# A change to a kernel

A Trainium2 kernel in raw Bass. Each change is traced through the code before it is run; then its result is given, and at the end why.

## The kernel

This version passes the check below. Parts that the changes do not touch are left out, as marked.

~~~python
import concourse.bass as bass
from concourse import mybir
from contextlib import ExitStack
F32 = mybir.dt.float32
F32R = mybir.dt.float32r
BF16 = mybir.dt.bfloat16
U8 = mybir.dt.uint8
ALU = mybir.AluOpType
ACT = mybir.ActivationFunctionType
P = 128
B, N, D = 32, 256, 384
NT = N // P
DC = D // P
HALVES = B // 2
EPS = 1e-5
GAT_HEADS, GAT_DIM = 12, 32
HEADS, HEAD_DIM = 6, 64
# ... lines 18 to 22 left out
def at(per_unit, half, u, n):
    return half * (2 * per_unit) + (u * per_unit + n + START)
def start(eng, *sems):
    for s in sems:
        eng.sem_inc(s, START)
def f32(ap):
    return ap.bitcast(F32)
def every_slot(eng, first, slot):
    last = first + (HALVES - 1)
# ... lines 32 to 34 left out
        half = first + pair
# ... lines 36 to 39 left out
def behind(cur, prev, heads, j, lag):
    unit, h = (cur, j - lag) if j >= lag else (prev, j - lag + heads)
    return (*unit, h) if unit else None
def held(eng, sem, value, passed):
    eng.wait_ge(sem, value)
    eng.sem_inc(passed, 1)
def product(pe, out, a, b, first=True, last=True):
# ... lines 47 to 54 stand in the diff
        def sem(name):
            return ctx.enter_context(nc.semaphore("g_" + name))
        x_sb = [sb(f"x{p}", [P, NT, D]) for p in range(2)]
        adj_sb = [sb(f"adj{p}", [P, NT, N], U8) for p in range(2)]
        mask = [sb(f"mask{p}", [P, NT, N], BF16) for p in range(2)]
        w_stage = sb("w_stage", [P, 2, DC, D])
# ... lines 61 to 71 stand in the diff
        xt_hi, xt_lo = sb("xt_hi", [P, DC, N], F32R), sb("xt_lo", [P, DC, N], F32R)
# ... lines 73 to 90 stand in the diff
        mv = sb("mv", [P, NT, 2])
        var = sb("var", [P, NT])
        rstd = sb("rstd", [P, NT])
        out_sb = [sb(f"out{p}", [P, NT, D]) for p in range(2)]
        z_ps = [ctx.enter_context(nc.psum_tensor(f"g_z{i}", [P, NT, N], F32)) for i in range(2)]
        pt_ps = [ctx.enter_context(nc.psum_tensor(f"g_pt{i}", [P, NT, N], F32)) for i in range(2)]
        cx_ps = [ctx.enter_context(nc.psum_tensor(f"g_cx{i}", [P, 512], F32)) for i in range(2)]
        pj_ps = [ctx.enter_context(nc.psum_tensor(f"g_pj{i}", [P, 512], F32)) for i in range(2)]
        passed = sem("passed")
        x_loaded = [sem(f"x_loaded{p}") for p in range(2)]
        stored = [sem(f"stored{p}") for p in range(2)]
# ... lines 102 to 132 stand in the diff
            def load(half, u):
                s = half * 2 + u
                sp.dma_start(x_sb[u][:, :, :], x[bass.ds(s, 1), :, :].rearrange("o (t p) d -> p (o t) d", p=P)).then_inc(x_loaded[u], 16)
                sp.dma_start(adj_sb[u][:, :, :], adj[bass.ds(s, 1), :, :].rearrange("o (t p) d -> p (o t) d", p=P)).then_inc(x_loaded[u], 16)
            def store(half, u):
                held(sp, ln_done, at(NT, half, u, NT), passed)
# ... lines 139 to 172 stand in the diff
                held(pool, aggr, at(NT, half, u, NT), passed)
# ... lines 174 to 228 stand in the diff
            def slot(cur, nxt, prev):
                for j in range(GAT_HEADS):
                    if cur:
# ... lines 232 to 269 stand in the diff
            for m in range(2):
                dve.wait_ge(w_hi_done, m + 1)
                dve.tensor_tensor(w_lo[:, m], w_stage[:, m], f32(w_hi[:, m]), ALU.subtract).then_inc(w_split, 1)
            dve.wait_ge(w_hi_done, 3)
            dve.tensor_tensor(sd_lo[:, :, :], sd_stage[:, :, :], f32(sd_hi[:, :, :]), ALU.subtract).then_inc(w_split, 1)
            def lo_of_step(half, u, k):
                ps = pj_bank(u, k)
# ... lines 277 to 319 stand in the diff
                    dve.bn_aggr(mv[:, t, :], stats[:, t, :]).then_inc(aggr, 1)
            def layer_norm(half, u):
                dve.wait_ge(stored[u], half * 16 + START)
                dve.wait_ge(rstd_done, at(1, half, u, 1))
                for t in range(NT):
                    dve.tensor_scalar(out_sb[u][:, t, :], mix[:, t, :], mv[:, t, 0:1], rstd[:, t:t + 1], ALU.subtract, ALU.mult).then_inc(ln_done, 1)
            def slot(cur, nxt, prev):
                for j in range(GAT_HEADS):
                    if cur:
                        held(dve, lrelu, at(GAT_HEADS, *cur, j + 1), passed)
                        for t in range(NT):
                            last = dve.tensor_tensor_reduce(
# ... lines 332 to 356 stand in the diff
        def _(pe):
            start(pe, pj_made, back_made, scores, transposed, contexts)
# ... lines 359 to 367 stand in the diff
                    for c in range(DC):
                        last = pe.transpose(ps[:, c * P:(c + 1) * P], x_sb[u][:, t, c * P:(c + 1) * P], ident[:, :])
                elif k in (H, H + 1, G, G + 1):
                    m = 0 if k in (H, H + 1) else 1
                    t = k - (H, G)[m]
                    rows = slice(t * P, (t + 1) * P)
                    for c in range(DC):
                        last = product(pe, ps[:, 0:D], (xt_hi[:, c, rows], xt_lo[:, c, rows]), (w_hi[:, m, c, :], w_lo[:, m, c, :]),
                                       first=c == 0, last=c == DC - 1)
                elif k in (TT, TT + 1):
                    t = k - TT
                    for c in range(DC):
                        last = pe.transpose(ps[:, c * P:(c + 1) * P], th[:, t, c * P:(c + 1) * P], ident[:, :])
                else:
                    for c in range(DC):
# ... lines 383 to 398 stand in the diff
                    if cur:
                        half, u = cur
                        if j == 0:
                            pe.wait_ge(pj_read, step(half, u, SD) + 1)
                            pe.wait_ge(mask_ready, at(1, half, u, 1))
                        pe.wait_ge(maxed, at(GAT_HEADS, half, u, j - 1))
                        for t in range(NT):
                            z = z_ps[j % 2][:, t, :]
                            pe.matmul(z, sel_dst[:, j, :], sd[u][:, :], start=True, stop=False)
                            pe.matmul(z, sd[u][:, t * P:(t + 1) * P], sel_src[:, j, :], start=False, stop=False)
                            last = pe.matmul(z, ident_bf[:, :], mask[u][:, t, :], start=False, stop=True)
# ... lines 410 to 437 stand in the diff
def attention_phase(nc, y, adj, w, b_col, b_row, ident_dram):
    STEPS = 7
    Q, K, V, O = range(4)
    with ExitStack() as ctx:
        def sb(name, shape, dt=F32):
            return ctx.enter_context(nc.sbuf_tensor("a_" + name, shape, dt))
        def sem(name):
            return ctx.enter_context(nc.semaphore("a_" + name))
        x_sb = [sb(f"x{p}", [P, NT, D]) for p in range(2)]
        adj_sb = [sb(f"adj{p}", [P, NT, N], U8) for p in range(2)]
        mask = [sb(f"mask{p}", [P, NT, N]) for p in range(2)]
        w_stage = sb("w_stage", [P, 4, DC, D])
# ... lines 450 to 452 left out
        ident = sb("ident", [P, P])
        half_neg = sb("half_neg", [P, NT])
        xt_hi, xt_lo = sb("xt_hi", [P, DC, N], F32R), sb("xt_lo", [P, DC, N], F32R)
# ... lines 456 to 461 left out
        probs = sb("probs", [P, 4, NT, N])
        nmax = sb("nmax", [P, 2, HEADS, NT])
        sums = sb("sums", [P, 2, HEADS, NT])
        recs = sb("recs", [P, 2, HEADS, NT])
        pt_hi, pt_lo = sb("pt_hi", [P, 2, NT, N], F32R), sb("pt_lo", [P, 2, NT, N], F32R)
        ct_hi, ct_lo = sb("ct_hi", [P, DC, N], F32R), sb("ct_lo", [P, DC, N], F32R)
        residual = [sb(f"residual{p}", [P, NT, D]) for p in range(2)]
        mix = sb("mix", [P, NT, D])
# ... lines 470 to 475 left out
        pt_ps = [ctx.enter_context(nc.psum_tensor(f"a_pt{i}", [P, NT, N], F32)) for i in range(2)]
        cx_ps = [ctx.enter_context(nc.psum_tensor(f"a_cx{i}", [P, 512], F32)) for i in range(2)]
        pj_ps = [ctx.enter_context(nc.psum_tensor(f"a_pj{i}", [P, 512], F32)) for i in range(2)]
        passed = sem("passed")
        x_loaded = [sem(f"x_loaded{p}") for p in range(2)]
        stored = [sem(f"stored{p}") for p in range(2)]
        ident_loaded, w_loaded = sem("ident_loaded"), sem("w_loaded")
        half_ready, zeros_ready = sem("half_ready"), sem("zeros_ready")
        w_hi_done, w_split, b_ready = sem("w_hi_done"), sem("w_split"), sem("b_ready")
        mask_ready, x_biased = sem("mask_ready"), sem("x_biased")
        pj_made = sem("pj_made")
        pj_hi = sem("pj_hi")
        pj_read = sem("pj_read")
        back_made, back_read = sem("back_made"), sem("back_read")
        v_hi_done, v_split = sem("v_hi_done"), sem("v_split")
        scores, maxed, exped = sem("scores"), sem("maxed"), sem("exped")
        inverted, normed = sem("inverted"), sem("normed")
        transposed, pt_hi_done, pt_split = sem("transposed"), sem("pt_hi_done"), sem("pt_split")
        contexts, ct_hi_done, ct_split = sem("contexts"), sem("ct_hi_done"), sem("ct_split")
        bn, aggr, var_eps, rstd_done, ln_done = sem("bn"), sem("aggr"), sem("var_eps"), sem("rstd_done"), sem("ln_done")
        X, C, VS = 0, 2, 5
        HI_STEPS = VS
        BACK_AT = VS
        PLAN = {0: X, 2: C + 1, 3: C + 2, 5: VS + 1}
        LATE_PLAN = {0: X + 1, 1: C, 4: VS}
        BACK_PLAN, LATE_BACK_PLAN = {4: 1}, {3: 0}
        T_LAG, C_LAG = 2, 3
        W_DMAS = 3 * 16
        def step(half, u, k):
            return at(STEPS, half, u, k)
        def pj_bank(u, k):
            return pj_ps[(u + 1 + k) % 2]
        def back_bank(u, t):
            return pj_ps[(u + 1 + BACK_AT + t) % 2]
# ... lines 510 to 519 left out
        def _(sp):
            def load(pair, u):
                sp.dma_start(x_sb[u][:, :, :], samples(pair, u)).then_inc(x_loaded[u], 16)
                sp.dma_start(adj_sb[u][:, :, :], adj[bass.ds(pair * 2 + u, 1), :, :].rearrange("o (t p) d -> p (o t) d", p=P)).then_inc(x_loaded[u], 16)
# ... lines 524 to 527 left out
            def store(half, pair, u):
                held(sp, ln_done, at(NT, half, u, NT), passed)
                sp.dma_start(samples(pair, u), out_sb[u][:, :, :]).then_inc(stored[u], 16)
            def load_again(half, u, pair):
                held(sp, x_biased, at(1, half, u, 1), passed)
                load(pair, u)
# ... lines 534 to 569 left out
            def make_mask(half, u):
                held(pool, x_loaded[u], half * 32 + 32, passed)
                pool.tensor_scalar(mask[u][:, :, :], adj_sb[u][:, :, :], -1.0, -NEG * HEAD_DIM ** 0.5, ALU.add, ALU.mult).then_inc(mask_ready, 1)
# ... lines 573 to 606 left out
            def hi_of_step(half, u, k):
                ps = pj_bank(u, k)
                if k >= VS:
                    t = k - VS
                    act.wait_ge(pj_read, step(half, u, k) + 1)
                    src = v[:, t, :].rearrange("p (h two d) -> p h two d", two=2, d=HEAD_DIM)
                    for s in range(2):
                        last = act.activation(v_hi[u][:, t, s::2, s * HEAD_DIM:(s + 1) * HEAD_DIM], src[:, :, s, :], ACT.Identity)
                    last.then_inc(v_hi_done, 1)
                    return
                act.wait_ge(pj_made, step(half, u, k) + 1)
                if k < C:
                    cols = slice((k - X) * P, (k - X + 1) * P)
                    act.activation(xt_hi[:, :, cols], ps[:, 0:D].rearrange("p (c n) -> p c n", c=DC), ACT.Identity).then_inc(pj_hi, 1)
                else:
                    c = k - C
                    for m in (Q, K):
                        last = act.activation(qk_hi[u][:, c, m, :], ps[:, m * N:(m + 1) * N], ACT.Identity, bias=bc[:, m, c:c + 1])
                    last.then_inc(pj_hi, 1)
# ... lines 626 to 681 left out
            def normalise(half, u, h):
                dve.wait_ge(exped, at(HEADS, half, u, h + 1))
                dve.reciprocal(recs[:, u, h, :], sums[:, u, h, :]).then_inc(inverted, 1)
                dve.wait_ge(inverted, at(HEADS, half, u, h + 1))
                for t in range(NT):
                    last = dve.tensor_scalar(probs[:, (HEADS * u + h) % 4, t, :], probs[:, (HEADS * u + h) % 4, t, :], recs[:, u, h, t:t + 1], None, ALU.mult)
                last.then_inc(normed, 1)
# ... lines 689 to 702 left out
            def statistics(half, u):
                for t in range(NT):
                    dve.wait_ge(back_read, at(NT, half, u, t + 1))
                    dve.bn_stats(stats[:, t, :], mix[:, t, :]).then_inc(bn, 1)
                for t in range(NT):
                    held(dve, bn, at(NT, half, u, t + 1), passed)
                    dve.bn_aggr(mv[:, t, :], stats[:, t, :]).then_inc(aggr, 1)
# ... lines 710 to 753 left out
        def _(pe):
            def make_step(half, u, k):
                ps = pj_bank(u, k)
                n = step(half, u, k)
                pe.wait_ge(pj_read, n if k == C else n - 1)
                if k in (BACK_AT, BACK_AT + 1):
                    pe.wait_ge(back_read, at(NT, half, u, k - BACK_AT - 3))
# ... lines 761 to 776 left out
                last.then_inc(pj_made, 1)
            def make_back(half, u, t, nxt):
                if t == 0:
                    pe.wait_ge(ct_split, at(DC, half, u, DC))
                if nxt:
                    pe.wait_ge(pj_read, step(*nxt, BACK_AT - 1 + t))
                else:
                    pe.wait_ge(pj_read, step(half, u, STEPS))
                    pe.wait_ge(back_read, at(NT, half, u, 0))
                rows = slice(t * P, (t + 1) * P)
                for c in range(DC):
                    last = product(pe, back_bank(u, t)[:, 0:D], (ct_hi[:, c, rows], ct_lo[:, c, rows]), (w_hi[:, O, c, :], w_lo[:, O, c, :]),
                                   first=c == 0, last=c == DC - 1)
                last.then_inc(back_made, 1)
            def begin(layer):
                pe.wait_ge(w_split, layer * 4 + 4)
                pe.wait_ge(back_read, layer * (NT * B) + START)
            def slot(cur, nxt, prev):
                for j in range(HEADS):
                    if cur:
                        half, u = cur
                        if j == 0:
                            pe.wait_ge(pj_read, step(half, u, VS))
                        pe.wait_ge(maxed, at(HEADS, half, u, j - 1))
# ... lines 801 to 805 left out
                        last.then_inc(scores, 1)
# ... lines 807 to 810 left out
                    if head := behind(cur, prev, HEADS, j, T_LAG):
                        half, u, h = head
                        i = (HEADS * u + h) % 4
                        pe.wait_ge(normed, at(HEADS, half, u, h + 1))
                        pe.wait_ge(pt_split, at(HEADS, half, u, h - 1))
# ... lines 816 to 819 left out
                    if head := behind(cur, prev, HEADS, j, C_LAG):
                        half, u, h = head
                        c = h // 2
                        pe.wait_ge(pt_split, at(HEADS, half, u, h + 1))
# ... lines 824 to 827 left out
                        for kt in range(NT):
                            last = product(pe, cx_ps[(3 * u + c) % 2][:, 0:N], (v_hi[u][:, kt, h, :], v_lo[u][:, kt, h, :]),
                                           (pt_hi[:, h % 2, kt, :], pt_lo[:, h % 2, kt, :]),
                                           first=h % 2 == 0 and kt == 0, last=h % 2 == 1 and kt == NT - 1)
                        last.then_inc(contexts, 1)
                    if nxt and j in LATE_PLAN:
                        make_step(*nxt, LATE_PLAN[j])
                    if prev and j in LATE_BACK_PLAN:
                        make_back(*prev, LATE_BACK_PLAN[j], nxt)
# ... lines 837 to 844 stand in the diff
    import concourse.bacc as bacc
    from concourse.bass_utils import run_bass_kernel_spmd
    a = {name: np.asarray(value) for name, value in inputs.items()}
    def rows_in(mats):
        return np.ascontiguousarray(np.stack([m.reshape(DC, P, -1) for m in mats]).transpose(2, 0, 1, 3))
    w_heads = a["L0_gnn_W"].transpose(1, 0, 2).reshape(D, D)
    w_sd = np.zeros((D, P), np.float32)
    for h in range(GAT_HEADS):
        rows = slice(h * GAT_DIM, (h + 1) * GAT_DIM)
        for q, name in enumerate(("L0_gnn_w_dst", "L0_gnn_w_dst", "L0_gnn_w_src", "L0_gnn_w_src")):
            w_sd[rows, 32 * q + h] = a[name][h, :, 0]
    sel = np.zeros((P, 2, GAT_HEADS), np.float32)
    for h in range(GAT_HEADS):
        for q in range(4):
            sel[32 * q + h, q // 2, h] = 1.0
    names = [f"L{layer}_gnn_" for layer in range(1, LAYERS + 1)]
    arrays = {
        "x": np.ascontiguousarray(a["x"]),
# ... lines 863 to 875 stand in the diff
    drams = [nc.dram_tensor(n, v.shape, mybir.dt.from_np(v.dtype), kind="ExternalInput").ap() for n, v in arrays.items()]
    y = nc.dram_tensor("y", (B, N, D), F32, kind="ExternalOutput").ap()
    build(nc, *drams, y)
    return run_bass_kernel_spmd(nc, [arrays], core_ids=[0]).results[0]["y"]
~~~

## The check

Each version is built for the chip and then run in the instruction-level simulator with its race detector on. The run must end, and the outputs must be finite and agree with the reference within bounds. A version can fail by a data race, a semaphore race, a deadlock, NaN or inf, wrong values, a read of memory that it has not written, or a refusal by the build. The simulator fills memory that was never written with NaN and refuses most reads of bytes that still belong to an earlier tile.

## Change 1, to the kernel above

~~~diff
--- before.py
+++ after.py
@@ -47,8 +47,9 @@
     pe.matmul(out, a[1], b[0], start=first, stop=False)
     pe.matmul(out, a[0], b[1], start=False, stop=False)
     return pe.matmul(out, a[0], b[0], start=False, stop=last)
-def gat_phase(nc, x, adj, y, w, w_sd, b_col, hb_row, ident_dram, sel_dram):
+def gat_phase(nc, x, adj, y, w, w_sd, b_row, hb_row, ident_dram, sel_dram, fold_dram):
     STEPS = 9
+    GROUPS = GAT_HEADS // 2
     with ExitStack() as ctx:
         def sb(name, shape, dt=F32):
             return ctx.enter_context(nc.sbuf_tensor("g_" + name, shape, dt))
@@ -61,11 +62,12 @@
         w_hi, w_lo = sb("w_hi", [P, 2, DC, D], F32R), sb("w_lo", [P, 2, DC, D], F32R)
         sd_stage = sb("sd_stage", [P, DC, P])
         sd_hi, sd_lo = sb("sd_hi", [P, DC, P], F32R), sb("sd_lo", [P, DC, P], F32R)
-        b_sb = sb("b", [P, 1])
+        b_sb = sb("b", [P, D])
         hb_sb = sb("hb", [P, D])
         ident = sb("ident", [P, P])
         ident_bf = sb("ident_bf", [P, P], BF16)
         sel = sb("sel", [P, 2, GAT_HEADS])
+        fold = sb("fold", [P, 2 * GAT_DIM])
         sel_dst = sb("sel_dst", [P, GAT_HEADS, P], F32R)
         sel_src = sb("sel_src", [P, GAT_HEADS, N], F32R)
         half_neg = sb("half_neg", [P, NT])
@@ -73,18 +75,17 @@
         th = sb("th", [P, NT, D])
         tt_hi, tt_lo = sb("tt_hi", [P, DC, N], F32R), sb("tt_lo", [P, DC, N], F32R)
         sd = [sb(f"sd{p}", [P, N], F32R) for p in range(2)]
-        h_hi = [sb(f"h_hi{p}", [P, NT, GAT_HEADS, P], F32R) for p in range(2)]
-        h_lo = [sb(f"h_lo{p}", [P, NT, GAT_HEADS, P], F32R) for p in range(2)]
+        h_split = [sb(f"h_split{p}", [P, NT, GAT_HEADS, P], F32R) for p in range(2)]
         gate = [sb(f"gate{p}", [P, NT, D]) for p in range(2)]
         v_sb = sb("v", [P, 3, NT, N])
-        probs = sb("probs", [P, 4, NT, N])
+        exps = sb("exps", [P, 4, NT, N])
         nmax = sb("nmax", [P, 2, GAT_HEADS, NT])
         sums = sb("sums", [P, 2, GAT_HEADS, NT])
         recs = sb("recs", [P, 2, GAT_HEADS, NT])
-        pt_hi, pt_lo = sb("pt_hi", [P, 2, NT, N], F32R), sb("pt_lo", [P, 2, NT, N], F32R)
-        ct = sb("ct", [P, DC, N])
-        ce = sb("ce", [P, DC, N])
-        cx = sb("cx", [P, DC, N])
+        pt_hi, pt_lo = sb("pt_hi", [P, 3, NT, N], F32R), sb("pt_lo", [P, 3, NT, N], F32R)
+        ct = [sb(f"ct{p}", [P, GROUPS, N]) for p in range(2)]
+        cx = sb("cx", [P, NT, D])
+        ce = sb("ce", [P, NT, D])
         residual = [sb(f"residual{p}", [P, NT, D]) for p in range(2)]
         mix = sb("mix", [P, NT, D])
         stats = sb("stats", [P, NT, 6])
@@ -102,31 +103,33 @@
         consts_loaded = sem("consts_loaded")
         consts_ready, zeros_ready, half_ready = sem("consts_ready"), sem("zeros_ready"), sem("half_ready")
         w_hi_done, w_split = sem("w_hi_done"), sem("w_split")
-        mask_ready, x_kept = sem("mask_ready"), sem("x_kept")
+        mask_ready, x_share, x_used = sem("mask_ready"), sem("x_share"), sem("x_used")
         pj_made = sem("pj_made")
         pj_hi = sem("pj_hi")
+        hi_copied = sem("hi_copied")
         pj_read = sem("pj_read")
         back_made, back_read = sem("back_made"), sem("back_read")
         scores, lrelu, maxed = sem("scores"), sem("lrelu"), sem("maxed")
-        exped, inverted, normed = sem("exped"), sem("inverted"), sem("normed")
+        exped, inverted = sem("exped"), sem("inverted")
         transposed, pt_hi_done, pt_split = sem("transposed"), sem("pt_hi_done"), sem("pt_split")
-        contexts, ctx_read, ctx_min, ctx_exp, elu_done = (
-            sem("contexts"), sem("ctx_read"), sem("ctx_min"), sem("ctx_exp"), sem("elu_done"))
+        contexts, ctx_read, ctx_bias, ctx_min, ctx_exp, elu_done = (
+            sem("contexts"), sem("ctx_read"), sem("ctx_bias"), sem("ctx_min"), sem("ctx_exp"), sem("elu_done"))
         gate_done = sem("gate_done")
         gated, summed, bn, aggr = sem("gated"), sem("summed"), sem("bn"), sem("aggr")
         var_eps, rstd_done, ln_done = sem("var_eps"), sem("rstd_done"), sem("ln_done")
         X, H, TT, SD, G = 0, 2, 4, 6, 7
-        BACK_AT = TT
-        HI_STEPS = SD + 1
-        PLAN = {0: X, 1: X + 1, 3: H, 4: H + 1, 7: TT, 8: TT + 1, 9: SD, 10: G, 11: G + 1}
-        BACK_PLAN = {5: 0, 6: 1}
-        T_LAG, C_LAG = 2, 3
+        PLAN = {0: X, 1: X + 1, 4: H, 5: H + 1, 6: TT, 7: TT + 1, 8: SD, 9: G, 10: G + 1}
+        BACK_PLAN = {4: 0, 5: 1}
+        BANK = {X: 0, X + 1: 1, H: 2, H + 1: 4, TT: 6, TT + 1: 7, SD: 8, G: 9, G + 1: 10}
+        HI_STEPS = {H: 1, H + 1: 2, SD: 3}
+        COPY_STEPS = {X: 1, X + 1: 2, TT: 3, TT + 1: 4}
+        T_LAG, C_LAG = 2, 4
         def step(half, u, k):
             return at(STEPS, half, u, k)
         def pj_bank(u, k):
-            return pj_ps[(u + 1 + k) % 2]
-        def back_bank(u, t):
-            return pj_ps[(u + 1 + BACK_AT + t) % 2]
+            return pj_ps[(u + 1 + BANK[k]) % 2]
+        def back_bank(u):
+            return pj_ps[u % 2]
         block = ctx.enter_context(nc.Block())
         @block.sync
         def _(sp):
@@ -139,34 +142,36 @@
                 sp.dma_start(y[bass.ds(half * 2 + u, 1), :, :].rearrange("o (t p) d -> p (o t) d", p=P), out_sb[u][:, :, :]).then_inc(stored[u], 16)
             start(sp, *stored)
             load(0, 0)
-            for tile, source in ((ident, ident_dram), (sel, sel_dram), (w_stage, w), (sd_stage, w_sd), (b_sb, b_col)):
+            for tile, source in ((ident, ident_dram), (sel, sel_dram), (fold, fold_dram), (w_stage, w), (sd_stage, w_sd)):
                 sp.dma_start(tile[:], source).then_inc(consts_loaded, 16)
-            sp.dma_start(hb_sb[:, :], hb_row.partition_broadcast(P)).then_inc(consts_loaded, 16)
+            for tile, row in ((b_sb, b_row), (hb_sb, hb_row)):
+                sp.dma_start(tile[:, :], row.partition_broadcast(P)).then_inc(consts_loaded, 16)
             load(0, 1)
-            def slot_of(nxt, prev, again):
-                if again:
-                    held(sp, x_kept, at(1, *nxt, 1), passed)
-                    load(*again)
-                if prev:
-                    store(*prev)
-            slot_of((0, 0), None, (1, 0))
-            slot_of((0, 1), None, (1, 1))
-            with sp.Fori(0, HALVES - 2) as half:
-                slot_of((half + 1, 0), (half, 0), (half + 2, 0))
-                slot_of((half + 1, 1), (half, 1), (half + 2, 1))
-            for half in range(HALVES - 2, HALVES):
-                for u in range(2):
-                    store(half, u)
+            def load_again(half, u):
+                held(sp, x_used, at(1, half, u, 1), passed)
+                load(half + 1, u)
+            load_again(0, 0)
+            load_again(0, 1)
+            store(0, 0)
+            with sp.Fori(0, HALVES - 2) as i:
+                load_again(i + 1, 0)
+                store(i, 1)
+                load_again(i + 1, 1)
+                store(i + 1, 0)
+            store(HALVES - 2, 1)
+            store(HALVES - 1, 0)
+            store(HALVES - 1, 1)
             for u in range(2):
                 sp.wait_ge(stored[u], 16 * HALVES + START)
         @block.gpsimd
         def _(pool):
-            start(pool, mask_ready, x_kept, normed, rstd_done, var_eps)
+            start(pool, mask_ready, x_share, x_used, ctx_bias, summed, rstd_done, var_eps)
             pool.memset(half_neg[:, :], -0.5).then_inc(half_ready, 1)
             for p in range(2):
-                pool.memset(f32(h_hi[p][:, :, :, :]), 0.0).then_inc(zeros_ready, 1)
-                pool.memset(f32(h_lo[p][:, :, :, :]), 0.0).then_inc(zeros_ready, 1)
-            def make_mask(half, u):
+                pool.memset(f32(h_split[p][:, :, :, :]), 0.0).then_inc(zeros_ready, 1)
+            def make_mask(half, u, prev):
+                if prev:
+                    pool.wait_ge(scores, at(GAT_HEADS, *prev, GAT_HEADS))
                 held(pool, x_loaded[u], half * 32 + 32, passed)
                 pool.tensor_scalar(mask[u][:, :, :], adj_sb[u][:, :, :], -1.0, -MASKED_GAT, ALU.add, ALU.mult).then_inc(mask_ready, 1)
             def inverse_std(half, u, eps):
@@ -174,55 +179,60 @@
                 pool.tensor_scalar(var[:, :], mv[:, :, 1], eps, None, ALU.add).then_inc(var_eps, 1)
                 pool.wait_ge(var_eps, at(1, half, u, 1))
                 pool.tensor_tensor(rstd[:, :], var[:, :], half_neg[:, :], ALU.pow).then_inc(rstd_done, 1)
-            def keep_x(half, u):
-                pool.wait_ge(pj_made, step(half, u, H))
-                held(pool, summed, at(NT, half, u, -NT), passed)
-                pool.tensor_copy(residual[u][:, :, :], x_sb[u][:, :, :]).then_inc(x_kept, 1)
-            def normalise(half, u, h):
-                pool.wait_ge(inverted, at(GAT_HEADS, half, u, h + 1))
-                i = h % 4
-                pool.tensor_tensor(probs[:, i], probs[:, i], recs[:, u, h, :].unsqueeze(2).to_broadcast([P, NT, N]), ALU.mult).then_inc(normed, 1)
+            def add_bias(half, u):
+                for t in range(NT):
+                    pool.wait_ge(back_read, at(NT, half, u, t + 1))
+                    last = pool.tensor_tensor(cx[:, t, :], cx[:, t, :], b_sb[:, :], ALU.add)
+                last.then_inc(ctx_bias, 1)
+            def total(half, u):
+                held(pool, gated, at(1, half, u, 1), passed)
+                pool.tensor_tensor(mix[:, :, :], mix[:, :, :], residual[u][:, :, :], ALU.add).then_inc(summed, 1)
+            def share_of_x(half, u):
+                pool.wait_ge(summed, at(1, half, u, -1))
+                held(pool, gate_done, at(NT, half, u, NT), passed)
+                pool.tensor_scalar(residual[u][:, :, :], gate[u][:, :, :], -1.0, 3.0, ALU.mult, ALU.add).then_inc(x_share, 1)
+                pool.wait_ge(x_share, at(1, half, u, 1))
+                pool.tensor_tensor(residual[u][:, :, :], residual[u][:, :, :], x_sb[u][:, :, :], ALU.mult).then_inc(x_used, 1)
             def slot(cur, nxt, prev):
                 for j in range(GAT_HEADS):
-                    if head := behind(cur, prev, GAT_HEADS, j, 1):
-                        normalise(*head)
                     if nxt and j == 2:
-                        make_mask(*nxt)
-                    if prev and j == 7:
+                        make_mask(*nxt, prev)
+                    if cur and j == 4:
+                        share_of_x(*cur)
+                    if prev and j == 6:
+                        add_bias(*prev)
+                    if prev and j == 8:
+                        total(*prev)
+                    if prev and j == 10:
                         inverse_std(*prev, 4 * EPS)
-                    if nxt and j == 8:
-                        keep_x(*nxt)
             pool.wait_ge(half_ready, 1)
             every_slot(pool, 0, slot)
-        def padded(tile, t):
-            g = tile[:, t, :, :].rearrange("p (c a) n -> p c (a n)", a=4)
-            return [g[:, :, a * (P + GAT_DIM):a * (P + GAT_DIM) + GAT_DIM] for a in range(4)]
+        def parts(u, t):
+            g = h_split[u][:, t, :, :].rearrange("p (c b) n -> p c (b n)", b=2)
+            firsts = (0, P + 2 * GAT_DIM)
+            return [(g[:, :, f:f + GAT_DIM], g[:, :, f + GAT_DIM:f + 2 * GAT_DIM]) for f in firsts]
         @block.scalar
         def _(act):
             start(act, pj_hi, lrelu, exped, pt_hi_done, ctx_read, ctx_exp, gate_done)
-            act.wait_ge(consts_loaded, 96)
+            act.wait_ge(consts_loaded, 7 * 16)
             for m in range(2):
                 act.activation(w_hi[:, m], w_stage[:, m], ACT.Identity).then_inc(w_hi_done, 1)
             act.activation(sd_hi[:, :, :], sd_stage[:, :, :], ACT.Identity).then_inc(w_hi_done, 1)
-            act.wait_ge(zeros_ready, 4)
-            def hi_of_step(half, u, k):
+            act.wait_ge(zeros_ready, 2)
+            def hi_of_step(half, u, k, prev):
                 ps = pj_bank(u, k)
                 act.wait_ge(pj_made, step(half, u, k) + 1)
-                if k in (X, X + 1):
-                    t = k - X
-                    act.activation(xt_hi[:, :, t * P:(t + 1) * P], ps[:, 0:D].rearrange("p (c n) -> p c n", c=DC), ACT.Identity).then_inc(pj_hi, 1)
-                elif k in (H, H + 1):
-                    t = k - H
-                    act.activation(th[:, t, :], ps[:, 0:D], ACT.Tanh)
-                    src = ps[:, 0:D].rearrange("p (c a e) -> p c a e", a=4, e=GAT_DIM)
-                    for a, dst in enumerate(padded(h_hi[u], t)):
-                        last = act.activation(dst, src[:, :, a, :], ACT.Identity)
-                    last.then_inc(pj_hi, 1)
-                elif k in (TT, TT + 1):
-                    t = k - TT
-                    act.activation(tt_hi[:, :, t * P:(t + 1) * P], ps[:, 0:D].rearrange("p (c n) -> p c n", c=DC), ACT.Identity).then_inc(pj_hi, 1)
-                elif k == SD:
+                if k == SD:
                     act.activation(sd[u][:, :], ps[:, 0:N], ACT.Identity).then_inc(pj_hi, 1)
+                    return
+                t = k - H
+                act.activation(th[:, t, :], ps[:, 0:D], ACT.Tanh)
+                src = ps[:, 0:D].rearrange("p (c b e) -> p c b e", b=2, e=GAT_DIM)
+                if prev:
+                    act.wait_ge(contexts, at(GAT_HEADS, *prev, GAT_HEADS))
+                for b, (hi, _) in enumerate(parts(u, t)):
+                    last = act.activation(hi, src[:, :, b, :], ACT.Identity)
+                last.then_inc(pj_hi, 1)
             def gate_tanh(half, u, t):
                 act.wait_ge(pj_read, step(half, u, G + t) + 1)
                 act.activation(gate[u][:, t, :], gate[u][:, t, :], ACT.Tanh, scale=0.5).then_inc(gate_done, 1)
@@ -232,38 +242,37 @@
                         act.wait_ge(scores, at(GAT_HEADS, *cur, j + 1))
                         act.wait_ge(exped, at(GAT_HEADS, *cur, j - 2))
                         act.activation(v_sb[:, j % 3], z_ps[j % 2][:, :, :], ACT.Relu, scale=-0.8).then_inc(lrelu, 1)
+                    if head := behind(cur, prev, GAT_HEADS, j, 1):
+                        half, u, h = head
+                        act.wait_ge(maxed, at(GAT_HEADS, half, u, h + 1))
+                        act.wait_ge(transposed, at(GAT_HEADS, half, u, h - 3))
+                        for t in range(NT):
+                            last = act.activation(exps[:, h % 4, t, :], v_sb[:, h % 3, t, :], ACT.Exp, scale=-1.0,
+                                                  bias=nmax[:, u, h, t:t + 1], accum_out=sums[:, u, h, t:t + 1])
+                        last.then_inc(exped, 1)
+                    if nxt and j in PLAN and PLAN[j] in HI_STEPS:
+                        hi_of_step(*nxt, PLAN[j], prev)
                     if head := behind(cur, prev, GAT_HEADS, j, T_LAG):
                         half, u, h = head
                         act.wait_ge(transposed, at(GAT_HEADS, half, u, h + 1))
-                        act.wait_ge(contexts, at(GAT_HEADS, half, u, h - 1))
-                        act.activation(pt_hi[:, h % 2], pt_ps[h % 2][:, :, :], ACT.Identity).then_inc(pt_hi_done, 1)
-                    if cur:
-                        half, u = cur
-                        act.wait_ge(maxed, at(GAT_HEADS, half, u, j + 1))
-                        act.wait_ge(transposed, at(GAT_HEADS, half, u, max(j - 3, -1)))
-                        for t in range(NT):
-                            last = act.activation(probs[:, j % 4, t, :], v_sb[:, j % 3, t, :], ACT.Exp, scale=-1.0,
-                                                  bias=nmax[:, u, j, t:t + 1], accum_out=sums[:, u, j, t:t + 1])
-                        last.then_inc(exped, 1)
+                        act.wait_ge(contexts, at(GAT_HEADS, half, u, h - 2))
+                        act.activation(pt_hi[:, h % 3], pt_ps[h % 2][:, :, :], ACT.Identity).then_inc(pt_hi_done, 1)
                     head = behind(cur, prev, GAT_HEADS, j, C_LAG)
-                    if head and head[2] % 4 == 3:
-                        half, u, h = head
-                        c = h // 4
+                    if head and head[2] % 2 == 1:
+                        half, u, h = head
+                        c = h // 2
                         act.wait_ge(contexts, at(GAT_HEADS, half, u, h + 1))
-                        act.wait_ge(elu_done, at(1, half, u, 0))
-                        act.activation(ct[:, c, :], cx_ps[(3 * u + c) % 2][:, 0:N], ACT.Identity, bias=b_sb[:, 0:1]).then_inc(ctx_read, 1)
-                    if prev and j == 3:
+                        act.activation(ct[u][:, c, :], cx_ps[c % 2][:, 0:N], ACT.Identity).then_inc(ctx_read, 1)
+                    if prev and j == 7:
                         act.wait_ge(ctx_min, at(1, *prev, 1))
                         act.activation(ce[:, :, :], ce[:, :, :], ACT.Exp).then_inc(ctx_exp, 1)
-                    if nxt and j in PLAN and PLAN[j] < G:
-                        hi_of_step(*nxt, PLAN[j])
                     if cur and j in (1, 2):
                         gate_tanh(*cur, j - 1)
             every_slot(act, 0, slot)
         @block.vector
         def _(dve):
-            start(dve, pj_read, back_read, maxed, inverted, pt_split, ctx_min, elu_done, gated, summed, bn, aggr, ln_done)
-            dve.wait_ge(consts_loaded, 96)
+            start(dve, pj_read, hi_copied, back_read, maxed, inverted, pt_split, ctx_min, elu_done, gated, bn, aggr, ln_done)
+            dve.wait_ge(consts_loaded, 7 * 16)
             dve.tensor_copy(ident_bf[:, :], ident[:, :])
             dve.tensor_copy(sel_dst[:, :, :], sel[:, 0, :].unsqueeze(2).to_broadcast([P, GAT_HEADS, P]))
             dve.tensor_copy(sel_src[:, :, :], sel[:, 1, :].unsqueeze(2).to_broadcast([P, GAT_HEADS, N])).then_inc(consts_ready, 1)
@@ -277,43 +286,50 @@
                 if k in (G, G + 1):
                     t = k - G
                     dve.wait_ge(pj_made, step(half, u, k) + 1)
+                    dve.wait_ge(x_used, at(1, half, u, -1))
+                    dve.wait_ge(gated, at(1, half, u, -1))
                     dve.tensor_tensor(gate[u][:, t, :], ps[:, 0:D], hb_sb[:, :], ALU.add).then_inc(pj_read, 1)
                     return
-                dve.wait_ge(pj_hi, at(HI_STEPS, half, u, k) + 1)
-                if k in (X, X + 1):
-                    cols = slice((k - X) * P, (k - X + 1) * P)
-                    dve.tensor_tensor(xt_lo[:, :, cols], ps[:, 0:D].rearrange("p (c n) -> p c n", c=DC), f32(xt_hi[:, :, cols]), ALU.subtract).then_inc(pj_read, 1)
-                elif k in (H, H + 1):
-                    t = k - H
-                    src = ps[:, 0:D].rearrange("p (c a e) -> p c a e", a=4, e=GAT_DIM)
-                    for a, (hi, lo) in enumerate(zip(padded(h_hi[u], t), padded(h_lo[u], t))):
-                        last = dve.tensor_tensor(lo, src[:, :, a, :], f32(hi), ALU.subtract)
+                if k in COPY_STEPS:
+                    hi, lo, first = (xt_hi, xt_lo, X) if k < H else (tt_hi, tt_lo, TT)
+                    cols = slice((k - first) * P, (k - first + 1) * P)
+                    src = ps[:, 0:D].rearrange("p (c n) -> p c n", c=DC)
+                    dve.wait_ge(pj_made, step(half, u, k) + 1)
+                    dve.tensor_copy(hi[:, :, cols], src).then_inc(hi_copied, 1)
+                    dve.wait_ge(hi_copied, at(len(COPY_STEPS), half, u, COPY_STEPS[k]))
+                    dve.tensor_tensor(lo[:, :, cols], src, f32(hi[:, :, cols]), ALU.subtract).then_inc(pj_read, 1)
+                    return
+                dve.wait_ge(pj_hi, at(len(HI_STEPS), half, u, HI_STEPS[k]))
+                if k in (H, H + 1):
+                    src = ps[:, 0:D].rearrange("p (c b e) -> p c b e", b=2, e=GAT_DIM)
+                    for b, (hi, lo) in enumerate(parts(u, k - H)):
+                        last = dve.tensor_tensor(lo, src[:, :, b, :], f32(hi), ALU.subtract)
                     last.then_inc(pj_read, 1)
-                elif k in (TT, TT + 1):
-                    cols = slice((k - TT) * P, (k - TT + 1) * P)
-                    dve.tensor_tensor(tt_lo[:, :, cols], ps[:, 0:D].rearrange("p (c n) -> p c n", c=DC), f32(tt_hi[:, :, cols]), ALU.subtract).then_inc(pj_read, 1)
                 elif k == SD:
                     for q in (1, 3):
                         rows = slice(32 * q, 32 * q + 32)
                         last = dve.tensor_tensor(sd[u][rows, :], ps[rows, 0:N], f32(sd[u][rows, :]), ALU.subtract)
                     last.then_inc(pj_read, 1)
-            def invert(half, u, h):
-                dve.wait_ge(exped, at(GAT_HEADS, half, u, h + 1))
-                dve.reciprocal(recs[:, u, h, :], sums[:, u, h, :]).then_inc(inverted, 1)
-            def mix_in(half, u, t):
-                dve.wait_ge(x_kept, at(1, half, u, 1))
+            def invert(half, u):
+                dve.wait_ge(exped, at(GAT_HEADS, half, u, GAT_HEADS))
+                dve.reciprocal(recs[:, u, :, :], sums[:, u, :, :]).then_inc(inverted, 1)
+            def divide(half, u, t):
+                dve.wait_ge(inverted, at(1, half, u, 1))
                 dve.wait_ge(back_made, at(NT, half, u, t + 1))
-                dve.tensor_tensor(mix[:, t, :], back_bank(u, t)[:, 0:D], residual[u][:, t, :], ALU.subtract).then_inc(back_read, 1)
-            def gate_in(half, u):
-                dve.wait_ge(gate_done, at(NT, half, u, NT))
+                dve.tensor_tensor(cx[:, t, :].rearrange("p (h e) -> p h e", e=GAT_DIM),
+                                  back_bank(u)[:, 0:D].rearrange("p (h e) -> p h e", e=GAT_DIM),
+                                  recs[:, u, :, t].unsqueeze(2).to_broadcast([P, GAT_HEADS, GAT_DIM]), ALU.mult).then_inc(back_read, 1)
+            def elu_argument(half, u):
+                dve.wait_ge(ctx_bias, at(1, half, u, 1))
+                dve.tensor_scalar(ce[:, :, :], cx[:, :, :], 0.0, None, ALU.min).then_inc(ctx_min, 1)
+            def elu_and_gate(half, u):
+                dve.wait_ge(ctx_exp, at(1, half, u, 1))
+                dve.scalar_tensor_tensor(cx[:, :, :], ce[:, :, :], -1.0, cx[:, :, :], ALU.add, ALU.max).then_inc(elu_done, 1)
+                dve.wait_ge(elu_done, at(1, half, u, 1))
+                dve.scalar_tensor_tensor(mix[:, :, :], gate[u][:, :, :], 1.0, cx[:, :, :], ALU.add, ALU.mult).then_inc(gated, 1)
+            def statistics(half, u):
+                dve.wait_ge(summed, at(1, half, u, 1))
                 for t in range(NT):
-                    dve.wait_ge(back_read, at(NT, half, u, t + 1))
-                    dve.scalar_tensor_tensor(mix[:, t, :], gate[u][:, t, :], 1.0, mix[:, t, :], ALU.add, ALU.mult).then_inc(gated, 1)
-                for t in range(NT):
-                    dve.wait_ge(gated, at(NT, half, u, t + 1))
-                    dve.scalar_tensor_tensor(mix[:, t, :], residual[u][:, t, :], 4.0, mix[:, t, :], ALU.mult, ALU.add).then_inc(summed, 1)
-                for t in range(NT):
-                    dve.wait_ge(summed, at(NT, half, u, t + 1))
                     dve.bn_stats(stats[:, t, :], mix[:, t, :]).then_inc(bn, 1)
                 for t in range(NT):
                     held(dve, bn, at(NT, half, u, t + 1), passed)
@@ -332,25 +348,23 @@
                                 out=v_sb[:, j % 3, t, :], in0=z_ps[j % 2][:, t, :], in1=v_sb[:, j % 3, t, :], scale=-1.0,
                                 scalar=BIG, op0=ALU.add, op1=ALU.min, accum_out=nmax[:, cur[1], j, t:t + 1])
                         last.then_inc(maxed, 1)
-                    if head := behind(cur, prev, GAT_HEADS, j, 1):
-                        invert(*head)
-                    if head := behind(cur, prev, GAT_HEADS, j, T_LAG):
-                        half, u, h = head
-                        dve.wait_ge(pt_hi_done, at(GAT_HEADS, half, u, h + 1))
-                        dve.tensor_tensor(pt_lo[:, h % 2], pt_ps[h % 2][:, :, :], f32(pt_hi[:, h % 2]), ALU.subtract).then_inc(pt_split, 1)
-                    if prev and j == 2:
-                        dve.wait_ge(ctx_read, at(DC, *prev, DC))
-                        dve.tensor_scalar(ce[:, :, :], ct[:, :, :], 0.0, None, ALU.min).then_inc(ctx_min, 1)
+                    if prev and j - 1 in BACK_PLAN:
+                        divide(*prev, BACK_PLAN[j - 1])
                     if nxt and j in PLAN:
                         lo_of_step(*nxt, PLAN[j])
-                    if prev and j == 3:
-                        dve.wait_ge(ctx_exp, at(1, *prev, 1))
-                        dve.scalar_tensor_tensor(cx[:, :, :], ce[:, :, :], -1.0, ct[:, :, :], ALU.add, ALU.max).then_inc(elu_done, 1)
-                    if prev and j in BACK_PLAN:
-                        mix_in(*prev, BACK_PLAN[j])
-                    if prev and j == 6:
-                        gate_in(*prev)
+                    if head := behind(cur, prev, GAT_HEADS, j, T_LAG):
+                        half, u, h = head
+                        dve.wait_ge(pt_hi_done, at(GAT_HEADS, half, u, h + 1))
+                        dve.tensor_tensor(pt_lo[:, h % 3], pt_ps[h % 2][:, :, :], f32(pt_hi[:, h % 3]), ALU.subtract).then_inc(pt_split, 1)
+                    if prev and j == 2:
+                        invert(*prev)
                     if prev and j == 7:
+                        elu_argument(*prev)
+                    if prev and j == 8:
+                        elu_and_gate(*prev)
+                    if prev and j == 10:
+                        statistics(*prev)
+                    if prev and j == 11:
                         layer_norm(*prev)
             every_slot(dve, 0, slot)
         @block.tensor
@@ -359,9 +373,9 @@
             def make_step(half, u, k):
                 ps = pj_bank(u, k)
                 n = step(half, u, k)
-                pe.wait_ge(pj_read, n if k in (H, SD) else n - 1)
-                if k in (BACK_AT, BACK_AT + 1):
-                    pe.wait_ge(back_read, at(NT, half, u, k - BACK_AT - 3))
+                pe.wait_ge(pj_read, n if k in (H, H + 1, TT, SD) else n - 1)
+                if k == TT + 1:
+                    pe.wait_ge(back_read, at(NT, half, u, -NT))
                 if k in (X, X + 1):
                     t = k - X
                     pe.wait_ge(x_loaded[u], half * 32 + 32)
@@ -383,16 +397,14 @@
                         last = product(pe, ps[:, 0:N], (sd_hi[:, c, :], sd_lo[:, c, :]), (tt_hi[:, c, :], tt_lo[:, c, :]),
                                        first=c == 0, last=c == DC - 1)
                 last.then_inc(pj_made, 1)
-            def make_back(half, u, t, nxt):
+            def make_back(half, u, t, cur, nxt):
                 if t == 0:
-                    pe.wait_ge(elu_done, at(1, half, u, 1))
-                if nxt:
-                    pe.wait_ge(pj_read, step(*nxt, BACK_AT - 1 + t))
+                    pe.wait_ge(ctx_read, at(GROUPS, half, u, GROUPS))
+                    pe.wait_ge(pj_read, step(*nxt, H) if nxt else step(*(cur or (half, u)), STEPS))
                 else:
-                    pe.wait_ge(pj_read, step(half, u, STEPS))
-                    pe.wait_ge(back_read, at(NT, half, u, 0))
-                for c in range(DC):
-                    last = pe.transpose(back_bank(u, t)[:, c * P:(c + 1) * P], cx[:, c, t * P:(t + 1) * P], ident[:, :])
+                    pe.wait_ge(back_read, at(NT, half, u, t))
+                for c in range(GROUPS):
+                    last = pe.matmul(back_bank(u)[:, c * 2 * GAT_DIM:(c + 1) * 2 * GAT_DIM], ct[u][:, c, t * P:(t + 1) * P], fold[:, :], start=True, stop=True)
                 last.then_inc(back_made, 1)
             def slot(cur, nxt, prev):
                 for j in range(GAT_HEADS):
@@ -410,28 +422,29 @@
                         last.then_inc(scores, 1)
                     if nxt and j in PLAN:
                         make_step(*nxt, PLAN[j])
-                    if prev and j in BACK_PLAN:
-                        make_back(*prev, BACK_PLAN[j], nxt)
                     if head := behind(cur, prev, GAT_HEADS, j, T_LAG):
                         half, u, h = head
-                        pe.wait_ge(normed, at(GAT_HEADS, half, u, h + 1))
+                        pe.wait_ge(exped, at(GAT_HEADS, half, u, h + 1))
                         pe.wait_ge(pt_split, at(GAT_HEADS, half, u, h - 1))
                         for t in range(NT):
                             for kt in range(NT):
-                                last = pe.transpose(pt_ps[h % 2][:, kt, t * P:(t + 1) * P], probs[:, h % 4, t, kt * P:(kt + 1) * P], ident[:, :])
+                                last = pe.transpose(pt_ps[h % 2][:, kt, t * P:(t + 1) * P], exps[:, h % 4, t, kt * P:(kt + 1) * P], ident[:, :])
                         last.then_inc(transposed, 1)
                     if head := behind(cur, prev, GAT_HEADS, j, C_LAG):
                         half, u, h = head
-                        c = h // 4
+                        c = h // 2
                         pe.wait_ge(pt_split, at(GAT_HEADS, half, u, h + 1))
-                        if h % 4 == 0:
-                            pe.wait_ge(ctx_read, at(DC, half, u, c - 1))
+                        if h % 2 == 0:
+                            pe.wait_ge(ctx_read, at(GROUPS, half, u, c - 1))
                         for kt in range(NT):
-                            last = product(pe, cx_ps[(3 * u + c) % 2][:, 0:N], (h_hi[u][:, kt, h, :], h_lo[u][:, kt, h, :]),
-                                           (pt_hi[:, h % 2, kt, :], pt_lo[:, h % 2, kt, :]),
-                                           first=h % 4 == 0 and kt == 0, last=h % 4 == 3 and kt == NT - 1)
+                            for part in (pt_lo, pt_hi):
+                                last = pe.matmul(cx_ps[c % 2][:, 0:N], h_split[u][:, kt, h, :], part[:, h % 3, kt, :],
+                                                 start=h % 2 == 0 and kt == 0 and part is pt_lo,
+                                                 stop=h % 2 == 1 and kt == NT - 1 and part is pt_hi)
                         last.then_inc(contexts, 1)
-            pe.wait_ge(consts_loaded, 96)
+                    if prev and j in BACK_PLAN:
+                        make_back(*prev, BACK_PLAN[j], cur, nxt)
+            pe.wait_ge(consts_loaded, 7 * 16)
             pe.wait_ge(consts_ready, 1)
             pe.wait_ge(w_split, 3)
             every_slot(pe, 0, slot)
@@ -837,8 +850,8 @@
             start(pe, pj_made, back_made, scores, transposed, contexts)
             pe.wait_ge(ident_loaded, 16)
             layers(pe, begin, slot)
-def build(nc, x, adj, gat_w, gat_sd, gat_b, gat_hb, att_w, att_b_col, att_b_row, ident, sel, y):
-    gat_phase(nc, x, adj, y, gat_w, gat_sd, gat_b, gat_hb, ident, sel)
+def build(nc, x, adj, gat_w, gat_sd, gat_b, gat_hb, att_w, att_b_col, att_b_row, ident, sel, fold, y):
+    gat_phase(nc, x, adj, y, gat_w, gat_sd, gat_b, gat_hb, ident, sel, fold)
     attention_phase(nc, y, adj, att_w, att_b_col, att_b_row, ident)
 def kernel(**inputs):
     import numpy as np
@@ -863,13 +876,14 @@
         "adj": np.ascontiguousarray(a["adj"]),
         "gat_w": rows_in([w_heads, a["L0_gnn_H_w"].T]),
         "gat_sd": rows_in([w_sd])[:, 0],
-        "gat_b": np.ascontiguousarray(np.tile(a["L0_gnn_b"], P // GAT_DIM).reshape(P, 1)),
+        "gat_b": np.tile(a["L0_gnn_b"], GAT_HEADS),
         "gat_hb": np.ascontiguousarray(a["L0_gnn_H_b"]),
         "att_w": np.stack([rows_in([a[n + m] for m in ("Wq", "Wk", "Wv", "Wf")]).reshape(P, -1) for n in names]),
         "att_b_col": np.stack([rows_in([a[n + m].reshape(D, 1) for m in ("bq", "bk")]).reshape(P, -1) for n in names]),
         "att_b_row": np.stack([np.concatenate([a[n + m] for m in ("bv", "bf")]) for n in names]),
         "ident": np.eye(P, dtype=np.float32),
         "sel": sel,
+        "fold": np.kron(np.eye(2), np.tile(np.eye(GAT_DIM), (2, 1))).astype(np.float32),
     }
     arrays = {n: np.ascontiguousarray(v) for n, v in arrays.items()}
     nc = bacc.Bacc("TRN2", target_bir_lowering=False, num_devices=1)
~~~

### Trace

1. The hunks, in order.
- Signature, `GROUPS = 6`; `b_sb` becomes [P, D]; `fold` [P, 64] is new.
- `h_hi`/`h_lo` merge into `h_split`; `exps` replaces `probs`; `pt_hi`/`pt_lo` get 3 slots; `ct` is [P, 6, N] twice; `cx` and `ce` become token-major.
- Semaphores: `x_share`, `x_used`, `hi_copied`, `ctx_bias` arrive; `x_kept`, `normed` go. `PLAN`, `BANK`, `HI_STEPS`, `COPY_STEPS`, `C_LAG = 4`, and `back_bank(u)` change.
- SP: 7 constants and a new load/store order. Pool: bias, `total`, `share_of_x`. ACT: exp lags by 1, hi steps only for H and SD. DVE: copies, one `invert`, `divide`, ELU, gate. PE: two products per key tile, fold matmuls.
- Host: `gat_b`, `fold`.

2. Do the pj banks hold? For nxt on parity u, `(u + 1 + BANK[k]) % 2` gives X: 1-u, X+1: u, H, H+1, TT: 1-u, TT+1: u, SD: 1-u, G: u, G+1: 1-u. X waits n-1, i.e. 8 reads of the preceding unit, whose G used 1-u. X+1 waits for 9, whose G+1 used u. H, H+1, TT, SD wait n, so each previous tenant of 1-u is read. G waits for 6 reads (TT+1 done), G+1 for 7 (SD done). All closed.

3. The back bank is u for prev, which shares parity with nxt. `make_back` t=0 waits `step(*nxt, H)`: X+1 was read. For t=1 it waits `back_read` at t=1, so the PE does not overwrite or collide with `divide`. TT+1 waits `at(NT, half, u, -NT)` = 4·half+2u-2, exactly prev's last value 4(half-1)+2u+2. Without nxt, `step(*(cur or (half, u)), STEPS)` covers cur's G+1 in bank u, or the last unit's own steps. Closed.

4. Deadlock around j=3..8? PE j=3 finishes contexts 12 of prev; ACT j=3 copies the last group; PE j=4 end makes back 0; DVE j=5 divides it before H+1; PE j=5 end needs that `back_read`; DVE j=6 divides 1; PE j=7 TT+1 needs it. ACT H at j=4 needs PE j=3 contexts. DVE j=5's `held(... lrelu ...)` needs PE score 5, issued at the start of j=5. Pool j=6 bias, DVE j=7 min, ACT j=7 exp, DVE j=8 gate, Pool j=8 sum, DVE j=10 statistics, Pool j=10 inverse, DVE j=11 norm: every wait points to an earlier place. No cycle.

5. Rotating slots. `exps[h % 4]` needs head h-4 transposed, count h-3: matches. For h=0 that is START-3, no longer clamped by `max(j - 3, -1)`. Can START be too small? Its value is left out, but `k - BACK_AT - 3` in the passing code already waits on START-3 at the first unit. `pt_hi[h % 3]` waits contexts h-2, so head h-3 is done; 12 is a multiple of 3 and 4, so rotation continues over units. `v_sb` needs exped j-2, head j-3: matches. PE writes `pt_ps[h % 2]` after pt_split h-1, and `cx_ps[c % 2]` after ctx_read c-1; six groups keep the parity across units.

6. Padding. `firsts = (0, P + 2 * GAT_DIM)` = 0 and 192. The even head has hi in columns 0-31 and lo in 32-63; the odd head's own 128 columns have hi at 64-95 and lo at 96-127. The rest stays zero from the memsets. Both heads accumulate into 128 rows, `start` only on the first `pt_lo` of the even head. `fold` = kron(I2, two stacked I32), shape (128, 64), adds hi and lo into columns 32·head. Six fold outputs of 64 columns fill 384 in one bank; each `start=True` clears written bits but not data (the Trainium skill's PSUM page), and none accumulates on another. Values are right.

7. Normalisation now follows the context: `recs[:, u, :, t]` per token and head, broadcast over 32. Output rows are query tokens of tile t, and `sums[..., t]` is indexed likewise. Bias follows the division, `gat_b` tiled 12 times to 384. The former `.reshape(P, 1)` is gone; would a two-dimensional bias break it? The inputs are not printed; tiling 32 values to a row fits the former use if it is one-dimensional. Algebra: old (g+1)(e-x)+4x equals new (g+1)e+(3-g)x. ELU is max(exp(min(c,0))-1, c). Same.

8. Removed waits. DVE no longer waits `gate_done` before reading `gate[u]`; it waits `ctx_exp`, a later ACT instruction than the tanh, and the ACT queue is strict FIFO. Is `gate[u]` overwritten early by G of nxt? `x_used` at -1 means units through prev, and `gated` at -1 likewise. `residual[u]` is rewritten after `summed` at -1, units through i-2: its last user. `mask[u]` waits for prev's 12 scores. `h_split[u]` waits for prev's 12 contexts; the DVE lo part waits `pj_hi`. `ct[u]` is overwritten only after later PE contexts, behind the `make_back` reads on the in-order PE. `cx` is rewritten by `divide` after DVE's own gate read, and Pool's add was awaited through `ctx_bias`. `mix` follows DVE's previous norm.

9. Pool order: `total` reads `residual` partition by partition as its own core wrote it, so the GPSIMD cross-core hazard does not arise. Pool touches no PSUM. Its `b_sb` read has no `consts_loaded` wait, but `back_read` comes from DVE after `wait_ge(consts_loaded, 7 * 16)`; 5+2 DMAs give 112.

10. Counts. `pj_hi` 3 per unit with values 1, 2, 3; `hi_copied` 4; `inverted`, `gated`, `summed`, `elu_done` 1; `ctx_read` 6. Every semaphore waited through `at` is in a `start` list, each on its incrementing engine.

11. SP. Loads: (0,0),(0,1), then half 1 twice, then the loop of 14 loads halves 2..15. Stores: (0,0); the loop gives (i,1),(i+1,0) through (14,0); then (14,1),(15,0),(15,1): 32. `x_used` of unit n falls in slot n at j=4 and `ln_done` in slot n+1 at j=11, so the order does not block. The x reload is after PE's X reads through `gate_done`, and after the mask read by Pool order.

12. Space: `h_split` saves 24576 bytes; pt adds 4096, ct about 9216, bias 1532, fold 256. The total shrinks. `divide` has one PSUM input, and the F32R copies resemble `sel_dst`.

13. No fault was found. The riskiest new access is `divide` sharing one bank with both back tiles and TT+1; `back_read` at t and at -NT closes it. The remaining doubts are the unseen slot driver, START and the bias shape. The forecast is a pass.

Verdict before the run: it passes the check (chance of passing: 85 in 100).

### Result

The version passed the check.

## Why change 1 passed

A near version failed with a data race:

~~~text
RaceCondition: Single-core race (core 0)
WRITE(g_gate0) without proper synchronization with prior op READ(g_gate0) which is DVE instruction #161, but this WRITE is only synchronized with DVE instructions through #160.
Prior Instruction I-1334 : DVE TensorScalarPtr wait:S[g_elu_done]>=R[DVE_tmp_1263] out=[dt.float32@g_mix_set:[[768, 128], [1, 768]]] in=[dt.float32@g_gate0_set:[[768, 128], [1, 768]], 1, dt.float32@g_cx_set:[[768, 128], [1, 768]]] op0=AluOpType.add reverse0=False op1=AluOpType.mult reverse1=False apply_transpose=False is_tensor_scalar_addr=False is_scalar_tensor_tensor=True is_tensor_tensor_scan=False negate_second_output=False  update:S[g_gated]++1
[cut]
~~~

From that version to this one:

~~~diff
--- before.py
+++ after.py
@@ -288,4 +288,5 @@
                     dve.wait_ge(pj_made, step(half, u, k) + 1)
                     dve.wait_ge(x_used, at(1, half, u, -1))
+                    dve.wait_ge(gated, at(1, half, u, -1))
                     dve.tensor_tensor(gate[u][:, t, :], ps[:, 0:D], hb_sb[:, :], ALU.add).then_inc(pj_read, 1)
                     return
~~~

The easiest place to break is the reuse of `gate[u]`. In one slot, `elu_and_gate(*prev)` at j == 8 reads `gate[u]`, and `lo_of_step` for G of `nxt`, same parity, writes it at j == 9. Both are DVE instructions.

What keeps it right is `dve.wait_ge(gated, at(1, half, u, -1))`, which is 2·half + u - 1 + START. `gated` rises once per unit, so this value means that every unit through `prev` has finished its gate product.

The near version lacked only that line. The other waits do not cover the read. `x_used` of `prev` was met a slot earlier. `elu_done` is raised just before the product. The `lrelu` wait at j == 9 leads back to scores that wait for `maxed` at count 8, that is through head 7 counted from 0, which DVE issues before the product. The message agrees: the prior read, #161, updates `g_gated`, and the write is ordered only through #160, likely the `elu_done` instruction. The printed message does not name the writing instruction; likely it is the G `tensor_tensor`.

The deciding rule comes from the message: the checker does not take DVE program order as ordering a write after a read. The Trainium skill's VectorE page measures stale data only for a read after a write, so harm on a chip from this pair is not run.

The trace in hindsight. The forecast was right. Step 8 decided it: it asked whether `gate[u]` is overwritten early and closed that with `gated` at -1, which recounts to units through `prev`. Step 13 ranked the shared back bank as riskiest, while the near version broke at `gate`.

Step 8 closed the DVE reads of `cx` and `mix` by DVE order alone, which the message shows is not enough. Their reuse comes in the next slot, where later semaphore round trips likely cover it; the pass settles it for the checker. The pass also settles the doubts left to unprinted lines or inputs: START (step 5), the bias shape (step 7) and the slot driver (step 13).

To carry over. When a change moves the last read of a reused buffer onto the same VectorE queue as its next write, check that something between them covers that very read: a wait on the semaphore it raises, a later semaphore round trip, or an explicit drain. A wait met by an earlier instruction of the chain, here `elu_done` or `x_used`, leaves it uncovered for the checker.
